# A change to a kernel

A Trainium2 kernel in raw Bass. Each change is traced through the code before it is run; then its result is given, and at the end why.

## The inputs

From the reference program:

~~~python
kernel_name = 'mk_flamingo_gated_d1_seqx_r8_8a0301'
~~~

The reference program's inputs, by name, type and shape:

~~~text
x: float32 [128, 64, 128]
ctx_1024: float32 [128, 64, 128]
g_xattn: float32 [1]
g_ffn: float32 [1]
L0_xattn_W_q: float32 [128, 128]
L0_xattn_b_q: float32 [128]
L0_xattn_W_k: float32 [128, 128]
L0_xattn_b_k: float32 [128]
L0_xattn_W_v: float32 [128, 128]
L0_xattn_b_v: float32 [128]
L0_xattn_W_o: float32 [128, 128]
L0_xattn_b_o: float32 [128]
L0_ffn_w_red: float32 [128, 16]
L0_ffn_wg: float32 [8, 16]
L0_ffn_W1: float32 [8, 128, 256]
L0_ffn_b1: float32 [8, 256]
L0_ffn_W2: float32 [8, 256, 128]
L0_ffn_b2: float32 [8, 128]
~~~

## The kernel

This version passes the check below. Parts that the changes do not touch are left out, as marked.

~~~python
from contextlib import ExitStack
import concourse.bass as bass
from concourse import mybir
ALU = mybir.AluOpType
ACT = mybir.ActivationFunctionType
F32 = mybir.dt.float32
BF16 = mybir.dt.bfloat16
U32 = mybir.dt.uint32
I32 = mybir.dt.int32
AX_X = mybir.AxisListType.X
P = 128
D = 128
H = 16
DK = D // H
S = 64
B = 128
N = B * S
CU = 4
CT = CU * P
NC = N // CT
NU = N // P
RT = 4
HI = H // RT
EPS = 1e-5
ISC = float(DK) ** -0.5
NE = 8
GD = 16
HID = 256
HH = HID // P
NT = (N + NE * (P - 1)) // P
RW = D + 16
NX = NE + 1
DX = D + NX
R_MEAN, R_RSTD, R_GATE, R_ID = DX - 1, DX, DX + 1, DX + 2
ROWS = N + P
NB = 16
LAG1, LAG2, LAGV, LAGO = 4, 10, 11, 12
GROUPS = [(0, 12), (12, 24), (24, 36), (36, 44), (44, 52), (52, 56), (56, 60), (60, 64)]
LAST, LISTED = len(GROUPS) - 1, 3
EARLY = GROUPS[LISTED][1]
T1 = (EARLY * P - NE * (P - 1)) // P
T2 = NT - T1
SLOTS = NU + LAGO
def route_slots(g):
    r = GROUPS[g][1]
    if g <= LISTED:
        return r + 12, r + 13, r + 14, r + 17, r + 18, r + (19 if g < LISTED else 18)
    if g < LAST - 1:
        return r + 11, r + 12, r + 12, r + 13, r + 14, r + 14
    return r + 11, r + 11, r + 11, r + 12, r + 12, r + 13
def gated_block(nc, x, ctx_in, g_xattn, g_ffn, W_q, b_q, W_k, b_k, W_v, b_v, W_o, b_o, w_red, wg, W1, b1, W2, b2, out):
    es = ExitStack()
    with es:
        def sb(name, shape, dt=F32):
            return es.enter_context(nc.sbuf_tensor(name, shape, dt))
        def pb(name, shape, dt=F32):
            return es.enter_context(nc.psum_tensor(name, shape, dt))
        def sem(name):
            return es.enter_context(nc.semaphore(name))
# ... lines 60 to 62 left out
        records = nc.dram_tensor("records", [NE * ROWS + P, RW], F32, kind="Internal").ap()
        b2_parts = nc.dram_tensor("b2_parts", [3, NE * D], BF16, kind="Internal").ap()
        ident = sb("ident", [P, P])
# ... lines 66 to 69 left out
        one, warm = sb("one", [1, 1]), sb("warm", [1, 1])
# ... lines 71 to 98 left out
        XR = sb("XR", [P, NU, RW])
        X = XR[:, :, 0:D]
        XC = [sb(f"XC{i}", [P, CU, D]) for i in range(3)]
        C = [sb(f"C{i}", [P, CU, D]) for i in range(2)]
# ... lines 103 to 109 left out
        cT, xwT = sb("cT", [P, CT]), sb("xwT", [P, P])
# ... lines 111 to 116 left out
        V = [sb(f"V{i}", [P, CU, H, 32]) for i in range(3)]
        mx = [sb(f"mx{i}", [P, RT, P // RT]) for i in range(2)]
        mS = [sb(f"mS{i}", [P, P], BF16) for i in range(2)]
        MD = [sb(f"MD{i}", [P, 2, P], BF16) for i in range(2)]
        PT = [sb(f"PT{i}", [P, H, S]) for i in range(2)]
        TV = sb("TV", [P, 2 * CU, 32])
        rec = sb("rec", [P, 2 * CU, 2])
        NV = sb("NV", [P, 2 * CU, 2, DK])
        OT = [sb(f"OT{i}", [P, P]) for i in range(2)]
# ... lines 126 to 133 left out
        eid, row = sb("eid", [P, NT], I32), sb("row", [P, NT], I32)
# ... lines 135 to 143 left out
        fx = [sb(f"fx{i}", [P, D]) for i in range(2)]
        fxT = [sb(f"fxT{i}", [P, P]) for i in range(2)]
        w1s = [sb(f"w1s{i}", [P, HID]) for i in range(2)]
        fgT = [sb(f"fgT{i}", [P, HH, P]) for i in range(2)]
        sc = pb("sc", [P, RT, 512])
        pv = pb("pv", [P, 512])
        m0, m1, m2 = (pb(n, [P, 512]) for n in ("m0", "m1", "m2"))
        x_in = [sem(f"x_in{i}") for i in range(3)]
        c_in = [sem(f"c_in{i}") for i in range(2)]
        qk_in, w_in = sem("qk_in"), sem("w_in")
        we_in, bp_out, bs_in, w1_in, w1_ok = (sem(n) for n in ("we_in", "bp_out", "bs_in", "w1_in", "w1_ok"))
        ident_ok, const_ok, zero_v, zero_p = sem("ident_ok"), sem("const_ok"), sem("zero_v"), sem("zero_p")
        pstep, one_ok = sem("pstep"), sem("one_ok")
# ... lines 157 to 165 left out
        q_ps, k_ps, v_ps = (sem(n) for n in ("q_ps", "k_ps", "v_ps"))
        qb_ok, qf_ok, kb_ok, kT_ok, v_ok = (sem(n) for n in ("qb_ok", "qf_ok", "kb_ok", "kT_ok", "v_ok"))
        kd_in = [sem(f"kd_in{i}") for i in range(2)]
        qd_in = [sem(f"qd_in{i}") for i in range(3)]
        md_ok = sem("md_ok")
        imask_ok, par_ok, bkp_ok = sem("imask_ok"), sem("par_ok"), sem("bkp_ok")
        s1_ps, mxa_ok, mx_ok, mT_ps, mS_ok, s2_ps, pt_ok = (sem(n) for n in ("s1_ps", "mxa_ok", "mx_ok", "mT_ps", "mS_ok", "s2_ps", "pt_ok"))
        pv_ps, tv_ok, rec_ok, nv_ok, ot_ok, x1_ok = (
            sem(n) for n in ("pv_ps", "tv_ok", "rec_ok", "nv_ok", "ot_ok", "x1_ok"))
        gsq_ok, gve_ok, g_pay, xw_ps, xwT_ok, xwt_ps, lgx_ok = (
            sem(n) for n in ("gsq_ok", "gve_ok", "g_pay", "xw_ps", "xwT_ok", "xwt_ps", "lgx_ok"))
        wt_ps, wt_ok, woc_ps, wox_ok, std_ok, peak_ok, lead_ok = (
            sem(n) for n in ("wt_ps", "wt_ok", "woc_ps", "wox_ok", "std_ok", "peak_ok", "lead_ok"))
# ... lines 179 to 186 left out
        NQK, NWI, NWE = 4, 9, 1 + NE
        def pv_turn(k):
            return k - LAGV + 1
        def block_of(t, b):
            return slice(32 * t, 32 * t + 32), slice(S * b, S * b + S)
        def tokens(n, b):
            u = n % CU
            return slice(P * u + S * b, P * u + S * b + S)
# ... lines 195 to 200 left out
        def first_of_four(i):
            return (i if i < T1 else i - T1) % 4 == 0
        def four(i):
            return range(i, min(i + 4, T1 if i < T1 else NT))
# ... lines 205 to 207 left out
            def load_x(c):
                sp.dma_start(XC[c % 3][:, :, :], x_t[:, CU * c:CU * c + CU]).then_inc(x_in[c % 3], 16)
            def load_c(c):
                sp.dma_start(C[c % 2][:, :, :], c_t[:, CU * c:CU * c + CU]).then_inc(c_in[c % 2], 16)
# ... lines 212 to 246 left out
            def next_loads(s):
                if s + 2 < NC:
                    sp.wait_ge(cT_ps, s + 1)
                    load_c(s + 2)
                if s + 3 < NC:
                    sp.wait_ge(xn_ok, s + 1)
                    sp.wait_ge(xb_ok, s + 1)
                    load_x(s + 3)
# ... lines 255 to 275 left out
            def record(i):
                q = i % NB
                if i >= NB:
                    sp.wait_ge(scat[q], 16 * (i // NB))
                if first_of_four(i):
                    row_of.update(zip(four(i), nc.values_load_multi_w_load_instructions(
                        row[0:1, four(i).start:four(i).stop], (mybir.EngineType.SP,), min_val=0, max_val=NE * ROWS,
                        skip_runtime_bounds_check_because="a count of rows, cut at the blank block's first")[1]))
                sp.dma_start(rr[q][:, :], records[bass.ds(row_of.pop(i), P), :]).then_inc(r_in[q], 16)
# ... lines 285 to 321 left out
            def with_bias(c):
                if c < 2:
                    pool.wait_ge(std_ok, 2)
                    nc.gpsimd.tensor_scalar(XR[:, CU * c:CU * c + CU, R_MEAN], XR[:, CU * c:CU * c + CU, R_MEAN], bmean[:, 1:2], None,
                                            ALU.add)
                nc.gpsimd.tensor_tensor(X[:, CU * c:CU * c + CU, :], XC[c % 3][:, :, :],
                                        tgbo[:, :].rearrange("p (o d) -> p o d", o=1).to_broadcast([P, CU, D]),
                                        ALU.add).then_inc(xb_ok, 1)
            def norm(c):
                deviation(c)
                pool.wait_ge(xT_ps, c)
                for u in range(CU):
                    i = nc.gpsimd.tensor_scalar(xn[:, u, :], XC[c % 3][:, u, :], mv[c % 2][:, u, 0:1], rstd[:, u:u + 1],
                                                ALU.subtract, ALU.mult)
                i.then_inc(xn_ok, 1)
                with_bias(c)
            def gate_norm(c):
                pool.wait_ge(gsq_ok, CU * c + CU)
                if c >= 1:
                    pool.wait_ge(g_pay, c)
                nc.gpsimd.tensor_scalar(gve[:, :], gsq[c % 2][:, :], 1.0 / D, EPS, ALU.mult, ALU.add).then_inc(gve_ok, 1)
                pool.wait_ge(gve_ok, c + 1)
                nc.gpsimd.tensor_tensor(XR[:, CU * c:CU * c + CU, R_RSTD], gve[:, :], mhalf[:, :], ALU.pow).then_inc(g_pay, 1)
            def fold_bias(half):
                pool.wait_ge(w1_in, 16 * 2 * NE)
                r = slice(NE // 2 * half, NE // 2 * half + NE // 2)
                nc.gpsimd.tensor_tensor(w1[:, r, :], w1[:, r, :], w1l[:, r, :], ALU.subtract).then_inc(w1_ok, 1)
            def send(first, last):
                for u in range(first, last):
                    for g in range(len(GROUPS)):
                        if u == GROUPS[g][0]:
                            pool.wait_ge(pos_ok, g + 1)
                            pool.wait_ge(gate_ok, g + 1)
                    nc.gpsimd.indirect_dma_start(out=records, out_offset=bass.IndirectOffsetOnAxis(ap=pos[:, u:u + 1], axis=0),
                                                 in_=XR[:, u, :], in_offset=None).then_inc(rec_out if u < EARLY else rec_late, 16)
# ... lines 357 to 387 left out
            def spread(c):
                pool.wait_ge(mS_ok, c + 1)
                if c == 0:
                    pool.wait_ge(imask_ok, 1)
                if c >= 2:
                    pool.wait_ge(s2_ps, CU * (c - 1))
                nc.gpsimd.tensor_tensor(MD[c % 2][:, :, :],
                                        mS[c % 2][:, :].rearrange("p (o t) -> p o t", o=1).to_broadcast([P, 2, P]),
                                        imask[:, :].rearrange("p (i o) -> p i o", o=1).to_broadcast([P, 2, P]),
                                        ALU.mult).then_inc(md_ok, 1)
# ... lines 398 to 423 left out
        def _(act):
# ... lines 425 to 431 left out
            def permuted(w, wp):
                nc.scalar.activation(wp[:, :].rearrange("p (t d i) -> p t d i", t=RT, d=DK),
                                     w[:, :].rearrange("p (t i d) -> p t d i", t=RT, d=DK), ACT.Copy).then_inc(perm_ok, 1)
            def permuted_biases():
                for i in range(2):
                    b_ = nc.scalar.activation(browp[:, i, :].rearrange("o (t d i) -> o t d i", t=RT, d=DK),
                                              brow[:, i, :].rearrange("o (t i d) -> o t d i", t=RT, d=DK), ACT.Copy)
                b_.then_inc(brow_ok, 1)
            permuted(wk, wkp)
            def bias_columns():
                act.wait_ge(bcol_ps, 1)
                nc.scalar.mul(b16[:, 0:1], m2[:, 0:1], ISC)
                nc.scalar.activation(b16[:, 1:2], m2[:, 1:2], ACT.Copy).then_inc(b16_ok, 1)
                act.wait_ge(b16_ok, 1)
                act.wait_ge(par_ok, 1)
                nc.scalar.activation(bkp[:, :], par[:, :], ACT.Copy, scale=b16[:, 1:2]).then_inc(bkp_ok, 1)
                act.wait_ge(bkp_ok, 1)
            def gate_exp(g):
                m = GROUPS[g][1] - GROUPS[g][0]
                act.wait_ge(diff_ok, g + 1)
                nc.scalar.activation(ey[:, 0:m, :], ex[:, 0:m, :], ACT.Exp).then_inc(ex_ok, 1)
            def gate_tanh(g):
                m = GROUPS[g][1] - GROUPS[g][0]
                act.wait_ge(diff_ok, g + 1)
                nc.scalar.activation(ey[:, 0:m, :], ex[:, 0:m, :], ACT.Tanh, scale=0.5).then_inc(ex_ok, 1)
            def squares(n):
                c, u = n // CU, n % CU
                act.wait_ge(x1_ok, n + 1)
                if n >= 1:
                    act.wait_ge(gsq_ok, n)
                if c >= 2 and u == 0:
                    act.wait_ge(g_pay, c - 1)
                nc.scalar.activation(dev2[:, :], X[:, n, :], ACT.Square, bias=XR[:, n, R_MEAN:R_MEAN + 1], scale=-1.0,
                                     accum_out=gsq[c % 2][:, u:u + 1]).then_inc(gsq_ok, 1)
            def reduced_weights():
                act.wait_ge(wgn_ps, 1)
                nc.scalar.activation(wredT[:, :], m2[0:GD, 0:P], ACT.Copy, accum_out=wmean[:, 0:1]).then_inc(wsum_ok, 1)
                act.wait_ge(wsum_ok, 1)
                nc.scalar.mul(wmean[:, 1:2], wmean[:, 0:1], -1.0 / D).then_inc(wsum_ok, 1)
                nc.scalar.activation(wgT[:, :], m2[0:GD, P:P + NE], ACT.Copy).then_inc(wgT_ok, 1)
                act.wait_ge(wsum_ok, 2)
                nc.scalar.activation(wredT[:, :], m2[0:GD, 0:P], ACT.Identity, bias=wmean[:, 1:2]).then_inc(wgT_ok, 1)
            def gate_weights_end():
                act.wait_ge(wc_ps, 1)
                nc.scalar.activation(wc[:, 0:NE], m2[:, 0:NE], ACT.Copy).then_inc(wc_ok, 1)
            def turned_weights():
                act.wait_ge(wt_ps, 1)
                nc.scalar.activation(wt[:, :, :].rearrange("p a c -> p (a c)"), pv[:, P:3 * P], ACT.Copy).then_inc(wt_ok, 1)
            def output_logits():
                act.wait_ge(woc_ps, 1)
                nc.scalar.activation(clog[:, :], pv[:, NX:2 * NX], ACT.Copy)
                nc.scalar.activation(wox[:, D:DX], pv[:, 0:NX], ACT.Copy).then_inc(wox_ok, 1)
            def turned_context(s):
                act.wait_ge(cT_ps, s + 1)
                if s >= 1:
                    act.wait_ge(v_ps, s)
                nc.scalar.activation(cT[:, :], m1[:, :], ACT.Copy).then_inc(cT_sb, 1)
            def keys(s):
                act.wait_ge(k_ps, s + 1)
                if s >= 1:
                    act.wait_ge(kd_in[(s - 1) % 2], 16 * HI * ((s - 1) // 2 + 1))
                nc.scalar.activation(kb[:, :], m1[:, :], ACT.Identity, bias=b16[:, 1:2]).then_inc(kb_ok, 1)
            def keys_turned(s):
                if s >= 3:
                    act.wait_ge(s2_ps, CU * (s - 2))
                for p in range(2):
                    i = nc.scalar.activation(kT[s % 3][:, :, :, p, :], m1[:, :].rearrange("r (u b k) -> r u b k", u=CU, b=2),
                                             ACT.Identity, bias=bkp[:, p:p + 1], scale=par[:, p:p + 1])
                i.then_inc(kT_ok, 1)
            def f_turned(k):
                act.wait_ge(f_tr, k + 1)
                if k >= 2:
                    act.wait_ge(f_h, k - 1)
                nc.scalar.activation(fxT[k % 2][:, :], sc[:, k % 2, 0:P], ACT.Copy).then_inc(f_xT, 1)
            def f_gelu(i):
                act.wait_ge(f_h, i + 1)
                if i >= 2:
                    act.wait_ge(f_o, i - 1)
                nc.scalar.activation(fgT[i % 2][:, :, :].rearrange("p m t -> p (m t)"), sc[:, 2 + i % 2, 0:HID],
                                     ACT.Gelu).then_inc(f_gT, 1)
            for k in range(SLOTS):
                s, j = k // CU, k % CU
                n = k - LAG2
                if 0 <= n < NU:
                    act.wait_ge(s2_ps, n + 1)
                    act.wait_ge(mxa_ok, min(k - LAG1 + 1, NU))
                    if n >= 2:
                        act.wait_ge(pv_ps, pv_turn(n - 2 + LAGV))
                    pt = PT[n % 2][:, :, :].rearrange("p (t i) q -> p t (i q)", t=RT)
                    nc.scalar.activation(pt[:, 0:2], sc[:, 0:2, 256:512], ACT.Exp)
                    act.wait_ge(mx_ok, min(k - LAG1 + 1, NU))
                    nc.scalar.activation(pt[:, 2:4], sc[:, 2:4, 256:512], ACT.Exp).then_inc(pt_ok, 1)
                if k == 7:
                    gate_weights_end()
                if k == 0:
                    turned_context(0)
                    permuted(wq, wqp)
                    permuted_biases()
                    bias_columns()
                    keys(0)
                if j == 0 and s < NC:
                    act.wait_ge(xT_ps, s + 1)
                    if s >= 2:
                        act.wait_ge(xw_ps, s - 1)
                    nc.scalar.activation(xT[s % 2][:, :], m0[:, :], ACT.Copy).then_inc(xT_sb, 1)
                if k == 0:
                    keys_turned(0)
# ... lines 539 to 546 left out
                if j == 2 and s < NC:
                    act.wait_ge(q_ps, s + 1)
                    if s >= 2:
                        act.wait_ge(s1_ps, CU * (s - 1))
                    nc.scalar.activation(qb[s % 2][:, :], m0[:, :], ACT.Identity, bias=b16[:, 0:1], scale=ISC).then_inc(qb_ok, 1)
                    if s >= 1:
                        act.wait_ge(qd_in[(s - 1) % 3], 16 * HI * ((s - 1) // 3 + 1))
                    nc.scalar.activation(Qf[:, :], m0[:, :], ACT.Identity, bias=b16[:, 0:1], scale=ISC).then_inc(qf_ok, 1)
                if j == 3 and s < NC:
                    act.wait_ge(v_ps, s + 1)
# ... lines 557 to 559 left out
                        act.wait_ge(pv_ps, pv_turn(CU * (s - 3) + CU - 1 + LAGV))
                    for p in range(2):
                        r = slice(S * p, S * p + S)
                        i = nc.scalar.activation(V[s % 3][r, :, :, DK * p:DK * p + DK].rearrange("p u h d -> p (u h) d"),
                                                 m1[r, :].rearrange("p (a d) -> p a d", d=DK), ACT.Copy)
                    i.then_inc(v_ok, 1)
                if j == 0 and 2 <= s < NC + 2:
                    act.wait_ge(mT_ps, s - 1)
                    if s >= 4:
                        act.wait_ge(md_ok, s - 3)
                    nc.scalar.activation(mS[s % 2][:, :], m2[:, 0:P], ACT.Copy, scale=-1.0).then_inc(mS_ok, 1)
                if j == 3 and 1 <= s < NC + 1:
                    act.wait_ge(xw_ps, s)
                    if s >= 2:
                        act.wait_ge(xwt_ps, s - 1)
                    nc.scalar.activation(xwT[:, :], m2[:, P:2 * P], ACT.Copy).then_inc(xwT_ok, 1)
                if k == 5:
                    reduced_weights()
                if k == 6:
                    turned_weights()
                if k == 10:
                    output_logits()
# ... lines 582 to 600 left out
        def _(dve):
            vc = [0]
            def link(i):
                vc[0] += 1
                i.then_inc(chain, 1)
                dve.wait_ge(chain, vc[0])
# ... lines 607 to 610 left out
            dve.wait_ge(ident_ok, 1)
            nc.vector.tensor_reduce(par[:, :], ident[:, :].rearrange("p (a l) -> p l a", l=2), AX_X, ALU.add).then_inc(par_ok, 1)
            nc.vector.memset(mx[0][:, :, :], 0.0)
            nc.vector.memset(mx[1][:, :, :], 0.0)
# ... lines 615 to 620 left out
            def stat(n):
                c, u = n // CU, n % CU
                if u == 0:
                    dve.wait_ge(x_in[c % 3], 16 * (c // 3 + 1))
                if c >= 1:
                    dve.wait_ge(mv_ok, n - CU + 1)
                nc.vector.bn_stats(st[:, u, :], XC[c % 3][:, u, :]).then_inc(st_ok, 1)
# ... lines 628 to 639 left out
            def norm(c):
                dve.wait_ge(rstd_ok, c + 1)
                if c >= 1:
                    dve.wait_ge(xT_ps, c)
                for u in range(CU):
                    i = nc.vector.tensor_scalar(xn[:, u, :], XC[c % 3][:, u, :], mv[c % 2][:, u, 0:1], rstd[:, u:u + 1],
                                                ALU.subtract, ALU.mult)
                i.then_inc(xn_ok, 1)
# ... lines 648 to 659 left out
            link(nc.vector.tensor_tensor(wg2[:, :], wgs[:, :], wgs[:, :], ALU.mult))
            nc.vector.tensor_reduce(nrm[:, 0:1], wg2[:, :], AX_X, ALU.add).then_inc(nrm_ok, 1)
            nc.vector.memset(Qd[1][:, :, :], 0.0).then_inc(zero_v, 1)
            norm(1)
            def bias_row():
                dve.wait_ge(bvo_ps, 1)
                link(nc.vector.tensor_tensor(tgbo[:, :], m2[:, 128:128 + D], bo[:, :], ALU.add))
                dve.wait_ge(tg_ok, 1)
                link(nc.vector.tensor_scalar(tgbo[:, :], tgbo[:, :], tg[:, 0:1], None, ALU.mult))
                link(nc.vector.tensor_reduce(bmean[:, 0:1], tgbo[:, :], AX_X, ALU.add))
                nc.vector.tensor_scalar_mul(bmean[:, 1:2], bmean[:, 0:1], 1.0 / D).then_inc(tgbo_ok, 1)
            def make_masks():
                with nc.allow_low_precision("zeros and ones"):
                    nc.vector.tensor_reduce(imask[:, :], ident[:, :].rearrange("p (a i l) -> p i a l", i=2, l=2),
                                            mybir.AxisListType.XY, ALU.add).then_inc(imask_ok, 1)
                link(nc.vector.tensor_reduce(usum[:, :].rearrange("p (a o) -> p a o", o=1),
                                             ident[:, :].rearrange("p (t a i) -> p a t i", t=RT, i=HI),
                                             mybir.AxisListType.XY, ALU.add))
                dve.wait_ge(par_ok, 1)
                link(nc.vector.tensor_tensor(upar[:, :, :], usum[:, 0:CU].rearrange("p (u o) -> p u o", o=1).to_broadcast([P, CU, 2]),
                                             par[:, :].rearrange("p (o l) -> p o l", o=1).to_broadcast([P, CU, 2]), ALU.mult))
                nc.vector.tensor_copy(usel[:, :, :, :].rearrange("p u l k -> p (u l) k"),
                                      upar[:, :, :].rearrange("p u (l o) -> p (u l) o", o=1).to_broadcast([P, 2 * CU, S])
                                      ).then_inc(sel_ok, 1)
            def v_sums(i):
                dve.wait_ge(hsel_ok, 1)
                dve.wait_ge(zero_p, i + 1)
                nc.vector.tensor_copy(V[i][:, :, :, 2 * DK:2 * DK + 2].rearrange("p u h r -> p (u h) r"),
                                      hsel[:, :].rearrange("p (o l) -> p o l", o=1).to_broadcast([P, CU * H, 2])
                                      ).then_inc(vden_ok, 1)
            def gate_weights():
                dve.wait_ge(nrm_ok, 2)
                link(nc.vector.tensor_scalar_max(nrm[:, 2:3], nrm[:, 1:2], 1e-4))
                link(nc.vector.reciprocal(nrm[:, 0:1], nrm[:, 2:3]))
                nc.vector.tensor_scalar(wgn[:, :], wgs[:, :], nrm[:, 0:1], None, ALU.mult).then_inc(wgn_ok, 1)
            def x_logits(c):
                dve.wait_ge(xwt_ps, c + 1)
                dve.wait_ge(mS_ok, c + 1)
                dve.wait_ge(std_ok, c + 1)
                nc.vector.tensor_tensor(XR[:, CU * c:CU * c + CU, D:D + NE],
                                        m2[:, 2 * P:3 * P].rearrange("p (u r) -> p u r", u=CU)[:, :, 0:NE],
                                        std[c % 3][:, :].rearrange("p (u o) -> p u o", o=1).to_broadcast([P, CU, NE]),
                                        ALU.mult).then_inc(lgx_ok, 1)
            def split_biases():
                dve.wait_ge(we_in, 16)
                link(nc.vector.tensor_copy(bhl[:, 0, :], bw[:, :]))
                link(nc.vector.tensor_tensor(br[:, 0, :], bw[:, :], bhl[:, 0, :], ALU.subtract))
                link(nc.vector.tensor_copy(bhl[:, 1, :], br[:, 0, :]))
                link(nc.vector.tensor_tensor(br[:, 1, :], br[:, 0, :], bhl[:, 1, :], ALU.subtract))
                nc.vector.tensor_copy(bhl[:, 2, :], br[:, 1, :]).then_inc(bhl_ok, 1)
            def wide(ap, m):
                return ap.rearrange("p (u o) -> p u o", o=1).to_broadcast([P, m, NE])
            def per_expert(ap, m):
                return ap.rearrange("p (o e) -> p o e", o=1).to_broadcast([P, m, NE])
            def route_peak(g):
                f, l = GROUPS[g]
                m = l - f
                e_, c_ = ex[:, 0:m, :], col[:, :, 0:m]
                dve.wait_ge(x1_ok, l)
                link(nc.vector.tensor_tensor(e_, XR[:, f:l, D:D + NE], per_expert(clog[:, 0:NE], m), ALU.add))
                nc.vector.tensor_reduce(c_[:, 0], e_, AX_X, ALU.max).then_inc(peak_ok, 1)
            def route_lead(g):
                m = GROUPS[g][1] - GROUPS[g][0]
                e_, k_, c_ = ex[:, 0:m, :], ky[:, 0:m, :], col[:, :, 0:m]
                dve.wait_ge(peak_ok, g + 1)
                link(nc.vector.tensor_tensor(e_, e_, wide(c_[:, 0], m), ALU.subtract))
                nc.vector.scalar_tensor_tensor(out=k_, in0=e_, scalar=0.0, in1=per_expert(rank[:, :], m), op0=ALU.is_equal,
                                               op1=ALU.mult).then_inc(lead_ok, 1)
            def route_pick(g):
                f, l = GROUPS[g]
                m = l - f
                k_, c_ = ky[:, 0:m, :], col[:, :, 0:m]
                dve.wait_ge(lead_ok, g + 1)
                link(nc.vector.tensor_reduce(c_[:, 1], k_, AX_X, ALU.max))
                nc.vector.tensor_tensor(oh[:, f:l, :], k_, wide(c_[:, 1], m), ALU.is_equal).then_inc(oh_ok, 1)
            def route_count(g, counts):
                m = GROUPS[g][1] - GROUPS[g][0]
                start = base[g - 1] if g else ebase
                dve.wait_ge(cnt_ps, g + 1)
                nc.vector.tensor_tensor(base[g][:, :], counts[:, m * NE:(m + 1) * NE], start[:, :], ALU.add)
                nc.vector.tensor_tensor(ky[:, 0:m, :], counts[:, 0:m * NE].rearrange("p (u e) -> p u e", e=NE),
                                        per_expert(start[:, :], m), ALU.add).then_inc(cnt_rd, 1)
            def route_place(g):
                f, l = GROUPS[g]
                m = l - f
                e_, k_ = ex[:, 0:m, :], ky[:, 0:m, :]
                dve.wait_ge(cnt_rd, g + 1)
                link(nc.vector.tensor_tensor(k_, k_, oh[:, f:l, :], ALU.mult))
                with nc.allow_low_precision("whole numbers"):
                    nc.vector.tensor_reduce(pos[:, f:l], k_, AX_X, ALU.add).then_inc(pos_ok, 1)
                dve.wait_ge(g_pay, l // CU)
                nc.vector.tensor_tensor(e_, e_, XR[:, f:l, R_RSTD:R_RSTD + 1].to_broadcast([P, m, NE]), ALU.mult).then_inc(diff_ok, 1)
# ... lines 752 to 764 left out
            def running(a, b):
                w = 1
                while w < NE:
                    nc.vector.tensor_copy(tl[:, b, 0:w], tl[:, a, 0:w])
                    link(nc.vector.tensor_tensor(tl[:, b, w:NE], tl[:, a, w:NE], tl[:, a, 0:NE - w], ALU.add))
                    a, b, w = b, a, 2 * w
                return a
            def whole(ap, up):
                link(nc.vector.tensor_single_scalar(ti[:, 1, :], ap, 7, ALU.arith_shift_right))
                link(nc.vector.tensor_copy(tl[:, up, :], ti[:, 1, :]))
            def tile_experts(first, count, ends):
                cm = cmpt[:, 0:count, :]
                link(nc.vector.tensor_tensor(cm, ends.rearrange("p (o e) -> p o e", o=1).to_broadcast([P, count, NE]),
                                             tile_no[:, 0:count].rearrange("p (t o) -> p t o", o=1).to_broadcast([P, count, NE]),
                                             ALU.is_le))
                link(nc.vector.tensor_reduce(rsum[:, 0:count], cm, AX_X, ALU.add))
                nc.vector.tensor_scalar_min(eid[:, first:first + count], rsum[:, 0:count], float(NE - 1)).then_inc(eid_ok, 1)
            def tile_rows(first, count, jumps, shift):
                cm = cmpt[:, 0:count, :]
                link(nc.vector.tensor_tensor(cm, cm, jumps.rearrange("p (o e) -> p o e", o=1).to_broadcast([P, count, NE]),
                                             ALU.mult))
                link(nc.vector.tensor_scalar(rowf[:, 0:count], tile_no[:, 0:count], float(P), shift, ALU.mult, ALU.add))
                dve.wait_ge(eid_ok, 1 if first == 0 else 2)
                link(nc.vector.tensor_reduce(rsum[:, 0:count], cm, AX_X, ALU.add))
                link(nc.vector.tensor_tensor(rowf[:, 0:count], rowf[:, 0:count], rsum[:, 0:count], ALU.add))
                nc.vector.tensor_scalar_min(row[:, first:first + count], rowf[:, 0:count], float(NE * ROWS)).then_inc(row_ok, 1)
# ... lines 791 to 830 left out
            def f_norm(i):
                q, p = i % NB, i % 2
                dve.wait_ge(r_in[q], 16 * (i // NB) + 16)
                if i >= 2:
                    dve.wait_ge(f_tr, i - 1)
                nc.vector.tensor_scalar(fx[p][:, 0:D - 1], rr[q][:, 0:D - 1], rr[q][:, R_MEAN:R_MEAN + 1], rr[q][:, R_RSTD:R_RSTD + 1],
                                        ALU.subtract, ALU.mult).then_inc(f_xn, 1)
            e_of = {}
            def f_weights(i):
                if first_of_four(i):
                    dve.wait_ge(eid_ok, 1 if i < T1 else 2)
                    e_of.update(zip(four(i), nc.values_load_multi_w_load_instructions(
                        eid[0:1, four(i).start:four(i).stop], (mybir.EngineType.DVE,), min_val=0, max_val=NE - 1,
# ... lines 844 to 850 left out
            for k in range(SLOTS):
                s, j = k // CU, k % CU
                n = k - LAG1
                if 0 <= n < NU:
                    c, u = n // CU, n % CU
                    dve.wait_ge(s1_ps, n + 1)
                    if c >= 2 and u == 0:
                        dve.wait_ge(mT_ps, c - 1)
                    for t, done in ((0, mxa_ok), (2, mx_ok)):
                        nc.vector.tensor_reduce(mx[c % 2][:, t:t + 2, HI * u:HI * u + HI],
                                                sc[:, t:t + 2, 0:256].rearrange("p t (i k) -> p t i k", i=HI),
                                                AX_X, ALU.max).then_inc(done, 1)
                n = k - LAGV
                if 0 <= n < NU:
                    dve.wait_ge(pv_ps, pv_turn(k))
                    nc.vector.transpose(TV[:, :, :].rearrange("p a r -> p (a r)"), pv[:, 0:2 * P]).then_inc(tv_ok, 1)
                n = k - LAGO
                if 0 <= n < NU:
                    dve.wait_ge(pv_ps, pv_turn(k))
                    dve.wait_ge(xb_ok, n // CU + 1)
                    dve.wait_ge(lgx_ok, n // CU + 1)
                    nc.vector.scalar_tensor_tensor(out=XR[:, n, 0:DX], in0=pv[:, 2 * P:2 * P + DX], scalar=tg[:, 0:1], in1=XR[:, n, 0:DX],
                                                   op0=ALU.mult, op1=ALU.add).then_inc(x1_ok, 1)
# ... lines 874 to 883 left out
                                            ALU.mult).then_inc(nv_ok, 1)
                if 2 * CU <= k + 7 < NU:
                    stat(k + 7)
                if 0 <= n < NU:
                    dve.wait_ge(nv_ok, n + 1)
                    nc.vector.transpose(OT[n % 2][:, :], NV[:, :, :, :].rearrange("p a l d -> p (a l d)")).then_inc(ot_ok, 1)
                if j == 1 and 2 <= s < NC + 2:
                    x_logits(s - 2)
                if k == 1:
                    gate_weights()
                    make_masks()
                if k == 2:
                    bias_row()
                if 5 <= k < 7:
# ... lines 898 to 924 left out
            def f_end(i):
                q = i % NB
                dve.wait_ge(f_o, i + 1)
                if i >= NB:
                    dve.wait_ge(scat[q], 16 * (i // NB))
                nc.vector.scalar_tensor_tensor(out=fo[q][:, :], in0=(m0, m1)[i % 2][:, 0:D], scalar=rr[q][:, R_GATE:R_GATE + 1],
                                               in1=rr[q][:, 0:D], op0=ALU.mult, op1=ALU.add).then_inc(f_out, 1)
# ... lines 932 to 951 left out
        def _(pe):
            def setup_attention():
                pe.wait_ge(brow_ok, 1)
                pe.wait_ge(pstep, 1)
                for g in range(2):
                    i = nc.tensor.matmul(m2[:, g:g + 1], browp[0:1, g, :], one[0:1, 0:1], start=True, stop=True)
                i.then_inc(bcol_ps, 1)
            def setup_out():
                pe.wait_ge(bvb_ok, 1)
                pe.wait_ge(b16_ok, 1)
                nc.tensor.matmul(m2[:, 128:128 + D], bvb[:, :], wox[:, 0:D], start=True, stop=True).then_inc(bvo_ps, 1)
            def setup_gate():
                pe.wait_ge(w_in, 16 * NWI)
                pe.wait_ge(tgbo_ok, 1)
                nc.tensor.transpose(m2[0:GD, 0:P], wred[:, :], ident[:, :])
                pe.wait_ge(wgn_ok, 1)
                nc.tensor.transpose(m2[0:GD, P:P + NE], wgn[:, :], ident[0:NE, 0:NE]).then_inc(wgn_ps, 1)
            def setup_turn():
                nc.tensor.transpose(pv[:, P:2 * P], wox[:, 0:D], ident[:, :])
                nc.tensor.transpose(pv[:, 2 * P:3 * P], tgbo[:, :], ident[:, :]).then_inc(wt_ps, 1)
            def setup_logits():
                pe.wait_ge(wt_ok, 1)
                pe.wait_ge(wc_ok, 1)
                for a in range(2):
                    i = nc.tensor.matmul(pv[:, NX * a:NX * a + NX], wt[:, a, :], wc[:, 0:NX], start=True, stop=True,
                                         skip_group_check=True)
                i.then_inc(woc_ps, 1)
            def setup_gate_end():
                pe.wait_ge(wgT_ok, 2)
                nc.tensor.matmul(m2[:, 0:NE], wredT[:, :], wgT[:, :], start=True, stop=True).then_inc(wc_ps, 1)
            def scores2(n):
                c, u = n // CU, n % CU
                for t in range(RT):
                    r = slice(32 * t, 32 * t + 32)
                    nc.tensor.matmul(sc[:, t, 256:512].rearrange("p (b i q) -> p i b q", b=2, i=2),
                                     usel[r, u, :, :].rearrange("r l k -> r (l k)"),
                                     MD[c % 2][r, :, :].rearrange("r i (b q) -> r i b q", b=2),
                                     start=True, stop=False, skip_group_check=True)
                for b in range(2):
                    for t in range(RT):
                        r = slice(32 * t, 32 * t + 32)
                        m = nc.tensor.matmul(sc[:, t, 256 + P * b:256 + P * b + P].rearrange("p (i q) -> p i q", i=2),
                                             kT[c % 3][r, u, b, :, :].rearrange("r l k -> r (l k)"),
                                             Qd[c % 3][r, :, tokens(n, b)], start=False, stop=True, skip_group_check=True)
                m.then_inc(s2_ps, 1)
            def scores1(n):
                c = n // CU
                for t in range(RT):
                    for b in range(2):
                        r, o = block_of(t, b)
                        m = nc.tensor.matmul(sc[o, t, 0:256].rearrange("p (i k) -> p i k", i=HI),
                                             qb[c % 2][r, tokens(n, b)], Kd[c % 2][r, :, tokens(n, b)],
                                             start=True, stop=True, skip_group_check=True)
                m.then_inc(s1_ps, 1)
            def peaks(k):
                n = k - LAG1
                if 0 <= n < NU:
                    c = n // CU
                    if n % CU == 0:
                        pe.wait_ge(qb_ok, c + 1)
                        pe.wait_ge(kd_in[c % 2], 16 * HI * (c // 2 + 1))
                    if n:
                        pe.wait_ge(mx_ok, n)
                    scores1(n)
            def scores(k):
                n = k - LAG2
                if 0 <= n < NU:
                    c = n // CU
                    if n % CU == 0:
                        pe.wait_ge(md_ok, c + 1)
                        pe.wait_ge(kT_ok, c + 1)
                        pe.wait_ge(qd_in[c % 3], 16 * HI * (c // 3 + 1))
                    if n == 0:
                        pe.wait_ge(sel_ok, 1)
                        pe.wait_ge(wc_ok, 1)
                    else:
                        pe.wait_ge(pt_ok, n)
                    pe.wait_ge(mx_ok, min(k - LAG1, NU))
                    scores2(n)
            def count(g, o):
                f, l = GROUPS[g]
                m = l - f
                pe.wait_ge(oh_ok, g + 1)
                nc.tensor.matmul(o[:, 0:m * NE], tri[:, :], oh[:, f:l, :].rearrange("p u e -> p (u e)"), start=True, stop=False,
                                 skip_group_check=True)
                for u in range(m):
                    i = nc.tensor.matmul(o[:, (u + 1) * NE:(m + 1) * NE].rearrange("p (w e) -> p w e", e=NE), ones[:, :],
                                         oh[:, f + u:f + u + 1, :].to_broadcast([P, m - u, NE]), start=False, stop=(u == m - 1),
                                         skip_group_check=True)
                i.then_inc(cnt_ps, 1)
            def values(k):
# ... lines 1043 to 1046 left out
                if no >= 1:
                    pe.wait_ge(x1_ok, min(no, NU))
                last = None
                if 0 <= n < NU:
                    c, u = n // CU, n % CU
                    pe.wait_ge(pt_ok, n + 1)
                    if u == 0:
                        pe.wait_ge(v_ok, c + 1)
# ... lines 1055 to 1070 left out
                    last.then_inc(pv_ps, 1)
            def x_logits(c):
                pe.wait_ge(xT_sb, c + 1)
                pe.wait_ge(wc_ok, 1)
                if c >= 1:
                    pe.wait_ge(lgx_ok, c)
                for u in range(CU):
                    i = nc.tensor.matmul(m2[32 * u:32 * u + 32, P:2 * P], wc[:, :], xT[c % 2][:, P * u:P * u + P],
                                         start=True, stop=True, skip_group_check=True)
                i.then_inc(xw_ps, 1)
            def context(s):
                pe.wait_ge(c_in[s % 2], 16 * (s // 2 + 1))
                if s >= 1:
                    pe.wait_ge(v_ok, s)
                for u in range(CU):
                    i = nc.tensor.transpose(m1[:, P * u:P * u + P], C[s % 2][:, u, :], ident[:, :])
                i.then_inc(cT_ps, 1)
            def keys(s):
                pe.wait_ge(cT_sb, s + 1)
                if s == 0:
                    pe.wait_ge(perm_ok, 1)
                nc.tensor.matmul(m1[:, :], wkp[:, :], cT[:, :], start=True, stop=True).then_inc(k_ps, 1)
            def f_rows(k):
                pe.wait_ge(f_xn, k + 1)
                nc.tensor.transpose(sc[:, k % 2, 0:P], fx[k % 2][:, :], ident[:, :]).then_inc(f_tr, 1)
            def f_hidden(k):
                p = k % 2
                pe.wait_ge(f_xT, k + 1)
                pe.wait_ge(f_w, k + 1)
                for m in range(HH):
                    i = nc.tensor.matmul(sc[:, 2 + p, P * m:P * m + P],
                                         w1s[p][:, P * m:P * m + P],
                                         fxT[p][:, :], start=True, stop=True, skip_group_check=True)
                i.then_inc(f_h, 1)
            pe.wait_ge(ident_ok, 1)
            for k in range(SLOTS):
                s, j = k // CU, k % CU
                scores(k)
                peaks(k)
                if k == SLOTS - 1:
                    f_hidden(0)
                    f_rows(1)
                values(k)
                if k == SLOTS - 2:
                    f_rows(0)
                if j == 3 and 1 <= s < NC + 1:
                    x_logits(s - 1)
                if j == 0 and s < NC:
                    if s == 0:
                        context(0)
                        keys(0)
                        setup_attention()
                    pe.wait_ge(xn_ok, s + 1)
                    if s >= 1:
                        pe.wait_ge(qf_ok, s)
                    for u in range(CU):
                        i = nc.tensor.transpose(m0[:, P * u:P * u + P], xn[:, u, :], ident[:, :])
                    i.then_inc(xT_ps, 1)
                    if s >= 1:
                        context(s)
                if j == 0 and 2 <= s < NC + 2:
                    pe.wait_ge(xwT_ok, s - 1)
                    nc.tensor.transpose(m2[:, 2 * P:3 * P], xwT[:, :], ident[:, :]).then_inc(xwt_ps, 1)
                    pe.wait_ge(mx_ok, CU * (s - 1))
                    nc.tensor.transpose(m2[:, 0:P], mx[s % 2][:, :, :].rearrange("p t r -> p (t r)"),
                                        ident[:, :]).then_inc(mT_ps, 1)
                if j == 1 and 1 <= s < NC:
                    keys(s)
                if j == 2 and s < NC:
                    pe.wait_ge(xT_sb, s + 1)
                    if s == 0:
                        pe.wait_ge(perm_ok, 2)
                    if k - 1 in count_at:
                        pe.wait_ge(cnt_rd, count_at[k - 1] + 1)
                    nc.tensor.matmul(m0[:, :], wqp[:, :], xT[s % 2][:, :], start=True, stop=True).then_inc(q_ps, 1)
                if j == 3 and s < NC:
                    pe.wait_ge(kb_ok, s + 1)
# ... lines 1148 to 1165 left out
                if k in count_at:
                    pe.wait_ge(xT_sb, min(s + 1, NC))
                    pe.wait_ge(qf_ok, min(s, NC))
                    count(count_at[k], m0)
            pe.wait_ge(eid_ok, 1)
# ... lines 1171 to 1173 left out
            def f_expert(k):
                e_of[k] = nc.values_load(eid[0:1, k:k + 1], (mybir.EngineType.PE,), min_val=0, max_val=NE - 1,
                                         skip_runtime_bounds_check_because="a count of experts, cut at the last one")
# ... lines 1177 to 1206 left out
_INS = ["x", "ctx_1024", "g_xattn", "g_ffn", "L0_xattn_W_q", "L0_xattn_b_q", "L0_xattn_W_k", "L0_xattn_b_k",
        "L0_xattn_W_v", "L0_xattn_b_v", "L0_xattn_W_o", "L0_xattn_b_o", "L0_ffn_w_red", "L0_ffn_wg",
        "L0_ffn_W1", "L0_ffn_b1", "L0_ffn_W2", "L0_ffn_b2"]
def kernel(**inputs):
# ... lines 1211 to 1216 left out
    for name in _INS:
        a = _np.ascontiguousarray(inputs[name])
        arrays[f"in_{name}"] = a
        args.append(nc.dram_tensor(f"in_{name}", a.shape, _mybir.dt.from_np(a.dtype), kind="ExternalInput").ap())
    args.append(nc.dram_tensor("out_0", (B, S, D), F32, kind="ExternalOutput").ap())
# ... lines 1222 to 1225 left out
~~~

## The check

Each version is built for the chip and then run in the instruction-level simulator with its race detector on. The run must end, and the outputs must be finite and agree with the reference within bounds. A version can fail by a data race, a semaphore race, a deadlock, NaN or inf, wrong values, a read of memory that it has not written, or a refusal by the build. The simulator fills memory that was never written with NaN and refuses most reads of bytes that still belong to an earlier tile.

## Change 1, to the kernel above

~~~diff
--- before.py
+++ after.py
@@ -147,7 +147,9 @@
         fgT = [sb(f"fgT{i}", [P, HH, P]) for i in range(2)]
         sc = pb("sc", [P, RT, 512])
         pv = pb("pv", [P, 512])
-        m0, m1, m2 = (pb(n, [P, 512]) for n in ("m0", "m1", "m2"))
+        m0, m1 = (pb(n, [P, 512]) for n in ("m0", "m1"))
+        hi = pb("hi", [P, 2, 256])
+        m2, m2x = sc[:, 2, 0:256], sc[:, 3, 0:P]
         x_in = [sem(f"x_in{i}") for i in range(3)]
         c_in = [sem(f"c_in{i}") for i in range(2)]
         qk_in, w_in = sem("qk_in"), sem("w_in")
@@ -169,7 +171,8 @@
         qd_in = [sem(f"qd_in{i}") for i in range(3)]
         md_ok = sem("md_ok")
         imask_ok, par_ok, bkp_ok = sem("imask_ok"), sem("par_ok"), sem("bkp_ok")
-        s1_ps, mxa_ok, mx_ok, mT_ps, mS_ok, s2_ps, pt_ok = (sem(n) for n in ("s1_ps", "mxa_ok", "mx_ok", "mT_ps", "mS_ok", "s2_ps", "pt_ok"))
+        s1_ps, mxa_ok, mx_ok, mT_ps, mS_ok, s2_ps, pth_ok, pt_ok, s1h_ps = (
+            sem(n) for n in ("s1_ps", "mxa_ok", "mx_ok", "mT_ps", "mS_ok", "s2_ps", "pth_ok", "pt_ok", "s1h_ps"))
         pv_ps, tv_ok, rec_ok, nv_ok, ot_ok, x1_ok = (
             sem(n) for n in ("pv_ps", "tv_ok", "rec_ok", "nv_ok", "ot_ok", "x1_ok"))
         gsq_ok, gve_ok, g_pay, xw_ps, xwT_ok, xwt_ps, lgx_ok = (
@@ -514,15 +517,24 @@
                 n = k - LAG2
                 if 0 <= n < NU:
                     act.wait_ge(s2_ps, n + 1)
-                    act.wait_ge(mxa_ok, min(k - LAG1 + 1, NU))
                     if n >= 2:
                         act.wait_ge(pv_ps, pv_turn(n - 2 + LAGV))
                     pt = PT[n % 2][:, :, :].rearrange("p (t i) q -> p t (i q)", t=RT)
-                    nc.scalar.activation(pt[:, 0:2], sc[:, 0:2, 256:512], ACT.Exp)
-                    act.wait_ge(mx_ok, min(k - LAG1 + 1, NU))
-                    nc.scalar.activation(pt[:, 2:4], sc[:, 2:4, 256:512], ACT.Exp).then_inc(pt_ok, 1)
+                    nc.scalar.activation(pt[:, 2:4], sc[:, 2:4, 256:512], ACT.Exp).then_inc(pth_ok, 1)
+                    act.wait_ge(mxa_ok, min(k - LAG1 + 1, NU))
+                    nc.scalar.activation(pt[:, 0:2], sc[:, 0:2, 256:512], ACT.Exp).then_inc(pt_ok, 1)
                 if k == 7:
                     gate_weights_end()
+                if j == 0 and 2 <= s < NC + 2:
+                    act.wait_ge(mT_ps, s - 1)
+                    if s >= 4:
+                        act.wait_ge(md_ok, s - 3)
+                    nc.scalar.activation(mS[s % 2][:, :], m2[:, 0:P], ACT.Copy, scale=-1.0).then_inc(mS_ok, 1)
+                if j == 3 and 1 <= s < NC + 1:
+                    act.wait_ge(xw_ps, s)
+                    if s >= 2:
+                        act.wait_ge(xwt_ps, s - 1)
+                    nc.scalar.activation(xwT[:, :], m2[:, P:2 * P], ACT.Copy).then_inc(xwT_ok, 1)
                 if k == 0:
                     turned_context(0)
                     permuted(wq, wqp)
@@ -563,16 +575,6 @@
                         i = nc.scalar.activation(V[s % 3][r, :, :, DK * p:DK * p + DK].rearrange("p u h d -> p (u h) d"),
                                                  m1[r, :].rearrange("p (a d) -> p a d", d=DK), ACT.Copy)
                     i.then_inc(v_ok, 1)
-                if j == 0 and 2 <= s < NC + 2:
-                    act.wait_ge(mT_ps, s - 1)
-                    if s >= 4:
-                        act.wait_ge(md_ok, s - 3)
-                    nc.scalar.activation(mS[s % 2][:, :], m2[:, 0:P], ACT.Copy, scale=-1.0).then_inc(mS_ok, 1)
-                if j == 3 and 1 <= s < NC + 1:
-                    act.wait_ge(xw_ps, s)
-                    if s >= 2:
-                        act.wait_ge(xwt_ps, s - 1)
-                    nc.scalar.activation(xwT[:, :], m2[:, P:2 * P], ACT.Copy).then_inc(xwT_ok, 1)
                 if k == 5:
                     reduced_weights()
                 if k == 6:
@@ -694,10 +696,11 @@
                 nc.vector.tensor_scalar(wgn[:, :], wgs[:, :], nrm[:, 0:1], None, ALU.mult).then_inc(wgn_ok, 1)
             def x_logits(c):
                 dve.wait_ge(xwt_ps, c + 1)
-                dve.wait_ge(mS_ok, c + 1)
+                if CU * (c + 2) >= LAG2:
+                    dve.wait_ge(pth_ok, CU * (c + 2) - LAG2 + 1)
                 dve.wait_ge(std_ok, c + 1)
                 nc.vector.tensor_tensor(XR[:, CU * c:CU * c + CU, D:D + NE],
-                                        m2[:, 2 * P:3 * P].rearrange("p (u r) -> p u r", u=CU)[:, :, 0:NE],
+                                        m2x.rearrange("p (u r) -> p u r", u=CU)[:, :, 0:NE],
                                         std[c % 3][:, :].rearrange("p (u o) -> p u o", o=1).to_broadcast([P, CU, NE]),
                                         ALU.mult).then_inc(lgx_ok, 1)
             def split_biases():
@@ -856,14 +859,15 @@
                     dve.wait_ge(s1_ps, n + 1)
                     if c >= 2 and u == 0:
                         dve.wait_ge(mT_ps, c - 1)
-                    for t, done in ((0, mxa_ok), (2, mx_ok)):
+                    for t, src, done in ((0, sc[:, 0:2, 0:256], mxa_ok), (2, hi[:, :, :], mx_ok)):
                         nc.vector.tensor_reduce(mx[c % 2][:, t:t + 2, HI * u:HI * u + HI],
-                                                sc[:, t:t + 2, 0:256].rearrange("p t (i k) -> p t i k", i=HI),
-                                                AX_X, ALU.max).then_inc(done, 1)
+                                                src.rearrange("p t (i k) -> p t i k", i=HI), AX_X, ALU.max).then_inc(done, 1)
                 n = k - LAGV
                 if 0 <= n < NU:
                     dve.wait_ge(pv_ps, pv_turn(k))
                     nc.vector.transpose(TV[:, :, :].rearrange("p a r -> p (a r)"), pv[:, 0:2 * P]).then_inc(tv_ok, 1)
+                if j == 0 and 2 <= s < NC + 2:
+                    x_logits(s - 2)
                 n = k - LAGO
                 if 0 <= n < NU:
                     dve.wait_ge(pv_ps, pv_turn(k))
@@ -887,8 +891,6 @@
                 if 0 <= n < NU:
                     dve.wait_ge(nv_ok, n + 1)
                     nc.vector.transpose(OT[n % 2][:, :], NV[:, :, :, :].rearrange("p a l d -> p (a l d)")).then_inc(ot_ok, 1)
-                if j == 1 and 2 <= s < NC + 2:
-                    x_logits(s - 2)
                 if k == 1:
                     gate_weights()
                     make_masks()
@@ -994,16 +996,17 @@
                                              kT[c % 3][r, u, b, :, :].rearrange("r l k -> r (l k)"),
                                              Qd[c % 3][r, :, tokens(n, b)], start=False, stop=True, skip_group_check=True)
                 m.then_inc(s2_ps, 1)
-            def scores1(n):
+            def scores1(n, tiles):
                 c = n // CU
-                for t in range(RT):
+                for t in tiles:
                     for b in range(2):
                         r, o = block_of(t, b)
-                        m = nc.tensor.matmul(sc[o, t, 0:256].rearrange("p (i k) -> p i k", i=HI),
+                        to = sc[o, t, 0:256] if t < 2 else hi[o, t - 2, :]
+                        m = nc.tensor.matmul(to.rearrange("p (i k) -> p i k", i=HI),
                                              qb[c % 2][r, tokens(n, b)], Kd[c % 2][r, :, tokens(n, b)],
                                              start=True, stop=True, skip_group_check=True)
-                m.then_inc(s1_ps, 1)
-            def peaks(k):
+                return m
+            def peaks_first(k):
                 n = k - LAG1
                 if 0 <= n < NU:
                     c = n // CU
@@ -1012,9 +1015,17 @@
                         pe.wait_ge(kd_in[c % 2], 16 * HI * (c // 2 + 1))
                     if n:
                         pe.wait_ge(mx_ok, n)
-                    scores1(n)
+                    scores1(n, (2,)).then_inc(s1h_ps, 1)
+            def peaks(k):
+                n = k - LAG1
+                if 0 <= n < NU:
+                    if k < LAG2:
+                        pe.wait_ge(s1h_ps, n + 1)
+                        if n:
+                            pe.wait_ge(mxa_ok, n)
+                    scores1(n, (0, 1, 3)).then_inc(s1_ps, 1)
             def scores(k):
-                n = k - LAG2
+                n, s, j = k - LAG2, k // CU, k % CU
                 if 0 <= n < NU:
                     c = n // CU
                     if n % CU == 0:
@@ -1026,7 +1037,12 @@
                         pe.wait_ge(wc_ok, 1)
                     else:
                         pe.wait_ge(pt_ok, n)
-                    pe.wait_ge(mx_ok, min(k - LAG1, NU))
+                    if j == 1 or n == 0:
+                        pe.wait_ge(mS_ok, s - 1)
+                        pe.wait_ge(lgx_ok, s - 1)
+                    if j == 0:
+                        pe.wait_ge(xwT_ok, min(s - 1, NC))
+                    pe.wait_ge(mxa_ok, min(k - LAG1, NU))
                     scores2(n)
             def count(g, o):
                 f, l = GROUPS[g]
@@ -1074,6 +1090,8 @@
                 pe.wait_ge(wc_ok, 1)
                 if c >= 1:
                     pe.wait_ge(lgx_ok, c)
+                if CU * c + 2 * CU - 1 >= LAG2:
+                    pe.wait_ge(pth_ok, CU * c + 2 * CU - LAG2)
                 for u in range(CU):
                     i = nc.tensor.matmul(m2[32 * u:32 * u + 32, P:2 * P], wc[:, :], xT[c % 2][:, P * u:P * u + P],
                                          start=True, stop=True, skip_group_check=True)
@@ -1105,6 +1123,7 @@
             pe.wait_ge(ident_ok, 1)
             for k in range(SLOTS):
                 s, j = k // CU, k % CU
+                peaks_first(k)
                 scores(k)
                 peaks(k)
                 if k == SLOTS - 1:
@@ -1115,6 +1134,14 @@
                     f_rows(0)
                 if j == 3 and 1 <= s < NC + 1:
                     x_logits(s - 1)
+                if j == 0 and 2 <= s < NC + 2:
+                    pe.wait_ge(xwT_ok, s - 1)
+                    if k >= LAG2:
+                        pe.wait_ge(pth_ok, k - LAG2 + 1)
+                    nc.tensor.transpose(m2x, xwT[:, :], ident[:, :]).then_inc(xwt_ps, 1)
+                    pe.wait_ge(mx_ok, CU * (s - 1))
+                    nc.tensor.transpose(m2[:, 0:P], mx[s % 2][:, :, :].rearrange("p t r -> p (t r)"),
+                                        ident[:, :]).then_inc(mT_ps, 1)
                 if j == 0 and s < NC:
                     if s == 0:
                         context(0)
@@ -1128,12 +1155,6 @@
                     i.then_inc(xT_ps, 1)
                     if s >= 1:
                         context(s)
-                if j == 0 and 2 <= s < NC + 2:
-                    pe.wait_ge(xwT_ok, s - 1)
-                    nc.tensor.transpose(m2[:, 2 * P:3 * P], xwT[:, :], ident[:, :]).then_inc(xwt_ps, 1)
-                    pe.wait_ge(mx_ok, CU * (s - 1))
-                    nc.tensor.transpose(m2[:, 0:P], mx[s % 2][:, :, :].rearrange("p t r -> p (t r)"),
-                                        ident[:, :]).then_inc(mT_ps, 1)
                 if j == 1 and 1 <= s < NC:
                     keys(s)
                 if j == 2 and s < NC:
~~~

### Trace

1. Hunks in order.
- PSUM: `m2` loses its bank. `hi` [P, 2, 256] is new; `m2` becomes `sc[:, 2, 0:256]` and `m2x` becomes `sc[:, 3, 0:P]`.
- Semaphores `pth_ok` and `s1h_ps` are added.
- ACT exp: high tiles first (`pth_ok`), low tiles second (`pt_ok`). The mS and xwT copies move up in the slot.
- DVE `x_logits`: waits on `pth_ok` instead of `mS_ok` and reads `m2x`. It moves from j == 1 to j == 0.
- DVE reduce: tiles 2, 3 are read from `hi`.
- PE `scores1` is split: tile 2 in `peaks_first`, tiles 0, 1, 3 in `peaks`.
- PE `scores`: new waits on `mS_ok`, `lgx_ok`, `xwT_ok`, and `mxa_ok` in place of `mx_ok`.
- PE `x_logits`: new wait on `pth_ok`. The two transposes at j == 0 move ahead of the xT transposes, with a `pth_ok` wait.

2. Constants: N = 64*128 = 8192, CT = 512, NC = 16, NU = 64, SLOTS = 64 + 12 = 76. PSUM: sc 4 banks, pv 1, m0 and m1 2, hi 2*256*4 = 2048 bytes, 1 bank. The total is 8, as before.

3. Do the printed uses of `m2` fit 256 columns? `m2[:, 128:128 + D]` ends at 256, `m2[0:GD, P:P + NE]` at 136, `m2[..., P:2 * P]` at 256. The former 2P:3P use goes to `m2x`. They fit.

4. Do tiles 2 and 3 collide in `hi`? The Trainium skill says writes by different row tiles into one bank and quadrant can collide. Tile 2 uses rows 64 to 95, tile 3 rows 96 to 127, and both write `hi`. For k < LAG2, `pe.wait_ge(s1h_ps, n + 1)` separates them. For 10 <= k <= 67, `scores2` lies between them: each tile's row group must serve three more matmuls, and the skill states that matmuls start and end in program order. Tile 2's `scores2` matmul occupies the same row group after its `hi` matmul, and tile 3's `hi` matmul starts only after all of those. The overlap closes by that order; whether the detector credits it is not stated.

5. Is `hi` overwritten early? `peaks_first` waits `mx_ok >= n`, incremented by the reduce that reads `hi` for unit n-1. Banks 0 and 1: `peaks` waits `mxa_ok >= n` below LAG2; from LAG2 on, `scores` has already waited `mxa_ok >= k - LAG1`, the same n. Closed.

6. Exp at k = 10, n = 0: the high read waits `s2_ps >= 1` and touches banks 2 and 3. DVE's reduce now reads `hi`, so no reduce shares them. The low read waits `mxa_ok >= 7`, after unit 6's read of banks 0 and 1. `pt_ok` is on the second activation and ACT is FIFO. Closed.

7. Bank 2 between ACT and PE. At k = 12 (s = 3, j = 0) PE waits `xwT_ok >= 2` and `pth_ok >= 3` (n = 2) and then transposes into `m2x` and `m2`. ACT reads `m2` after `mT_ps >= 2`. The next PE write of bank 2 is `scores(13)`, waiting `mS_ok >= 2` and `lgx_ok >= 2`. At k = 15, PE `x_logits(2)` waits `pth_ok >= 8 + 8 - 10 = 6`, which is n = 5. ACT's xwT read follows, and `scores(16)` waits `xwT_ok >= 3`. At k = 10, the `n == 0` arm waits counts of 1 after k = 8. Closed for the middle trips.

8. Bank 3 between DVE and ACT. DVE `x_logits(1)` at k = 12 waits `pth_ok >= 12 - 10 + 1 = 3`, so the exp of that slot has finished with bank 3. The next exp needs `scores(13)`, which waits `lgx_ok`. Closed.

9. Does the moved DVE call stall a middle slot? At k = 12, PE runs `values(12)` before the transposes, DVE's TV transpose waits on that same `pv_ps`, and only then does DVE wait `xwt_ps`. `x_logits` now precedes the x1 update, whose `lgx_ok` need of n // CU + 1 = 1 is met. ACT's mS waits `mT_ps`, which needs `pth_ok` already given at the head of the slot. The body of `values` is partly left out; no printed line makes a cycle here.

10. Setup use of bank 2: `setup_attention` at k = 0 and the gate weights write it long before unit 0's scores. `scores` at n = 0 waits `wc_ok`, which follows ACT's read in `gate_weights_end`. PE `x_logits(0)` at k = 7 also waits `wc_ok`. Closed.

11. Do the new counts exist on the last trips? `scores` acts for n = k - 10 < 64, so k reaches 73. At k = 69: s = 17, j = 1, waits `mS_ok >= 16` and `lgx_ok >= 16`. At k = 72: s = 18, j = 0, waits `xwT_ok >= min(17, 16) = 16`, which exists, since xwT runs for s = 1 to 16. At k = 73: s = 18, j = 1, n = 63, so `if j == 1 or n == 0` holds and PE executes `pe.wait_ge(mS_ok, s - 1)`, a wait for 17.

12. How high does `mS_ok` go? Its printed increment stands under `if j == 0 and 2 <= s < NC + 2`, s = 2 to 17, which is 16 increments of 1. `lgx_ok` is incremented under the same range, 16 times, and the following wait also asks for 17. The `xwT_ok` and `mxa_ok` waits are cut by `min`; these two are not. No printed line adds a seventeenth increment, and the chunk count NC = 16 gives no work that would.

13. Consequence: PE stops before `scores2(63)`. `s2_ps` stays at 63, so ACT stops at `act.wait_ge(s2_ps, n + 1)` in slot 73. PE never reaches `values(73)`, so DVE's later waits on `pv_ps` cannot be met. `f_rows(0)` at k = 74 is never issued either, and PE's feed-forward matmuls never start.

14. Weighing: the row-tile sharing of `hi` is the riskiest new access and closes by matmul order with `scores2` in between. The unmet wait in slot 73 is certain on every schedule, and no race was found in an earlier slot. The forecast is that the run hangs with PE waiting for `mS_ok` to reach 17 when only 16 increments exist.

Verdict before the run: it deadlocks (chance of passing: 3 in 100).

### Result

The version failed with a data race.

~~~text
PsumBankConflict: PSUM bank conflict (core 0): PE WRITE(hi) and the earlier PE WRITE(hi) both use PSUM bank 7, partitions 0-31, and nothing orders them: the earlier instruction is PE instruction #126 and engine PE is only synchronized with PE instructions through #124. PSUM collision: two Tensor Engine matmuls from different row tiles (stationary operands at SBUF partitions 64 and 96, tiling mode 32x64) write the same PSUM bank quadrant (partitions 0-63 and 0-63) without ordering. The PE array runs different row tiles of one tiling mode concurrently; on trn2 this is NRT error 1004 (PSUM_COLLISION) at 4 or more fp32 columns per matmul and silently wrong sums at 1-2 columns.
Prior Instruction I-6438 :  PE Matmult wait:S[mx_ok]>=6 out=[dt.float32@hi_set:[[512, 64], [1, 256]]] in=[dt.bfloat16@Kd1_set+131328:[[2048, 32], [512, 4], [1, 64]], dt.bfloat16@qb1_set+33024:[[512, 32], [1, 64]]] start_tensor_calc=True stop_tensor_calc=True tile_size=(32, 64) tile_position=(64, 0) 
Current Instruction I-6464 :  PE Matmult out=[dt.float32@hi_set+256:[[512, 64], [1, 256]]] in=[dt.bfloat16@Kd1_set+196864:[[2048, 32], [512, 4], [1, 64]], dt.bfloat16@qb1_set+49408:[[512, 32], [1, 64]]] start_tensor_calc=True stop_tensor_calc=True tile_size=(32, 64) tile_position=(96, 0) 
~~~

## Trying a fix

The message pairs tile 2's b == 0 matmul of unit 6, I-6438 (`mx_ok` >= 6, rows 64, `hi[0:64, 0, :]`), with tile 3's, I-6464 (rows 96, offset 256, `hi[0:64, 1, :]`). Both write bank 7. Unit 6 runs at k = 10 = LAG2, where the new `if k < LAG2` drops the `s1h_ps` wait. Step 4 relied on `scores2` in between, but queue order does not order different row tiles of one tiling mode. A repair needs a completion wait for tile 2 in every slot; `peaks` has it already, and only its guard is at fault. The `mxa_ok` wait may stay guarded, since `scores` supplies it. Separately, step 12 recounts rightly: slot 73 wants 17 from `mS_ok` and `lgx_ok`, which each end at 16. Both need the cut by NC.

~~~diff
--- before.py
+++ after.py
@@ -1020,8 +1020,7 @@
                 n = k - LAG1
                 if 0 <= n < NU:
-                    if k < LAG2:
-                        pe.wait_ge(s1h_ps, n + 1)
-                        if n:
-                            pe.wait_ge(mxa_ok, n)
+                    pe.wait_ge(s1h_ps, n + 1)
+                    if k < LAG2 and n:
+                        pe.wait_ge(mxa_ok, n)
                     scores1(n, (0, 1, 3)).then_inc(s1_ps, 1)
             def scores(k):
@@ -1039,6 +1038,6 @@
                         pe.wait_ge(pt_ok, n)
                     if j == 1 or n == 0:
-                        pe.wait_ge(mS_ok, s - 1)
-                        pe.wait_ge(lgx_ok, s - 1)
+                        pe.wait_ge(mS_ok, min(s - 1, NC))
+                        pe.wait_ge(lgx_ok, min(s - 1, NC))
                     if j == 0:
                         pe.wait_ge(xwT_ok, min(s - 1, NC))
~~~

`s1h_ps` reaches n + 1 when tile 2's last matmul ends, so tile 3 starts after it; the increment is issued earlier in the same slot, so no cycle forms. The next unit's tile 2 already waits `mx_ok`. Slot 73 now asks for 16 and 16, which exist. The remaining risk is in later slots that the first run never reached and in left-out uses of `m2`, now in bank 2. Passing is likelier than not. Chance of passing: 77 in 100.

The patched version passed the check.

The run confirms both edits together: no race is reported and the run ends, though neither edit was tested alone and the patched version was not run on a chip. The wait orders tile 3 after tile 2 on PE itself, so it cures the fault. It also holds back tiles 0 and 1, which write banks of their own; a wait just before tile 3 would keep that overlap.

## Why change 1 failed

The Trainium skill's PSUM page sets the rule: different row tiles may not access one bank at once, and software must synchronize them. Before the change each tile wrote its own bank, `sc[o, t, 0:256]`. The second fault's rule: a wait's count may not exceed the increments made. On a chip an overlap gives error 1004; whether the matmuls in between always prevent it is not settled (not run).

The trace in hindsight. Step 4 found the exact pair and closed it wrongly: "The overlap closes by that order; whether the detector credits it is not stated". It took matmuls on tile 2's row group as synchronization. The code showed the need: `pe.wait_ge(s1h_ps, n + 1)` exists for this pair and stands only under `if k < LAG2:`.

Step 14's "no race was found in an earlier slot" falls with it, and with it the ranking: slot 10 comes long before slot 73.

Steps 11 to 13 hold on a recount, but the race stopped the first run before that hang could show. The patched version cuts both counts with `min(s - 1, NC)` and ends; the hang itself was not run alone.

To carry over. When a change puts the outputs of two TensorE row tiles of one tiling mode into the same PSUM bank and quadrant, check in every slot range that the second write waits for the first to complete, directly or through another engine that waited for it, or that an explicit drain stands between them; issue order and unrelated matmuls in between are not that wait.
